# A change to a kernel

A Trainium2 kernel in raw Bass. Each change is traced through the code before it is run; then its result is given, and at the end why.

## The inputs

From the reference program:

~~~python
kernel_name = 'mk_recurrent_d1_jaxref_r8_8d5eb6'
~~~

The reference program's inputs, by name, type and shape:

~~~text
L0_attn_hidden_states: float32 [2, 1024, 512]
L0_attn_W_in: float32 [2048, 512]
L0_attn_conv_w: float32 [1024, 4]
L0_attn_conv_b: float32 [1024]
L0_attn_W_x: float32 [64, 1024]
L0_attn_W_dt: float32 [1024, 32]
L0_attn_b_dt: float32 [1024]
L0_attn_A_log: float32 [1024, 16]
L0_attn_D: float32 [1024]
L0_attn_W_out: float32 [512, 1024]
L0_ffn_gate_w: float32 [512, 8]
L0_ffn_expert_w: float32 [8, 512, 512]
~~~

## The kernel

This version passes the check below. Parts that the changes do not touch are left out, as marked.

~~~python
from contextlib import ExitStack
import concourse.bass as bass
from concourse import mybir
F32 = mybir.dt.float32
I32 = mybir.dt.int32
ALU = mybir.AluOpType
ACT = mybir.ActivationFunctionType
AX_X = mybir.AxisListType.X
P = 128
BATCH, SEQ, H = 2, 1024, 512
D_IN, N, K, R, E = 1024, 16, 4, 32, 8
TOK = BATCH * SEQ
TC = 512
NCH = TOK // TC
PER_ROW = SEQ // TC
NT = D_IN // P
HK = H // P
TT = TC // P
NG = 4
NQ = N // NG
CH = P // NG
NR = P // CH
UNITS = NR * NQ
SSM = R + 2 * N
ONES_ROW = 64
RMS_EPS, LN_EPS = 1e-6, 1e-5
LNEXP, SILU = "natural_log_exp_and_others", "silu_and_others"
TILES = NCH * NT
QUADS = NQ * TILES
RING = 4
REP = 16 * NR
RT = SEQ // P
SLOTS = 2 * RT + E - 1
ROWS = SLOTS * P
POOL_QUADS = {k: (0, 1, 2) if 1 < k < 14 else () for k in range(16)}
SLOT_STEPS = {2: (None, 0), 3: (1, 2), 4: (3, 4), 5: (5, 6), 6: (7, 8), 7: (9, 10),
              8: (11, 12), 9: (13, 14), 10: (15, 16), 11: (17, 18), 12: (19, 20), 13: (21, 22)}
EARLY_X = {3: 1, 4: 3, 5: 5, 6: 7}
LATE_X = {2: 0, 3: 2, 4: 4, 5: 6}
def slots_at(c, t):
    return SLOT_STEPS.get(NT * (c % PER_ROW) + t, (None, None))
def early_x(c, t):
    return EARLY_X.get(t) if c < NCH - 1 else None
def late_x(c, t):
    return LATE_X.get(t) if c < NCH - 1 else None
def pool_pairs(m):
    return sum(on_pool(k) for k in range(m))
def on_pool(m):
    return m % NQ in POOL_QUADS.get(m // NQ % (PER_ROW * NT), ())
def dve_pairs(m):
    return m - pool_pairs(m)
def kept_states(m):
    c, rest = divmod(m, NQ * NT)
    kept = 2 * NQ * NT * ((c + 1) // 2)
    return kept + (2 * rest if c % PER_ROW < PER_ROW - 1 else 0)
def scan_moe(nc, x, wx_in, wg_in, wdt_in, wxp, wring, gate_w, means, a_log, conv_w, conv_b, d_skip,
             token_ids, route_consts, bc_dram, rep_rows, xn_rows, xnT_rows, order, slot_rows, s_rows, out):
    with ExitStack() as ctx:
        def sb(name, *shape, dtype=F32):
            return ctx.enter_context(nc.sbuf_tensor(name, [P, *shape], dtype))
        def ps(name, *shape):
            return ctx.enter_context(nc.psum_tensor(name, [P, *shape], F32))
        def sem(name):
            return ctx.enter_context(nc.semaphore(name))
# ... lines 65 to 112 left out
        before, ones, slot_no = consts[:, 0:P], consts[:, P:2 * P], consts[:, 2 * P:2 * P + SLOTS]
# ... lines 114 to 121 left out
        def x_bank(j):
            return (x_ps[:, :], sc[:, 2, :], sc[:, 3, :])[j % 3] if j < NT else x_ps[:, :]
        def padded(j):
            if j >= NT or j % 3 == 0:
                return x_pad[:, :]
            return drive[:, 1 + j % 3, 0:2, :].rearrange("p r t -> p (r t)")[:, 0:TC + K - 1]
        def out_bank(c, i):
            if c < NCH - 1:
                return x_ps[:, :] if i % 2 == 0 else f_ps[:, :]
            return (x_ps[:, :], dt_ps[:, :], f_ps[:, :], sc[:, 0, :])[i]
        def gate_bank(c, t):
            return x_ps if t == NT - 1 and c < NCH - 1 else dt_ps
        def residual(c, i):
            return w_ring[:, 1, i, :] if c < NCH - 1 else b_all[:, i, :]
        def xn_part(c, h):
            return xnT[:, c, h, :] if c < 2 else later_xnT[:, c - 2, h, :]
# ... lines 138 to 196 left out
        def column(t, q, r):
            return t * UNITS + q * NR + r
        def low_done(eng, m):
            if on_pool(m):
                eng.wait_ge(pool_ok, pool_pairs(m + 1))
            else:
                eng.wait_ge(low_ok, dve_pairs(m + 1))
        def drives_done(eng, count):
            eng.wait_ge(first_ok, 2)
            if count > 1:
                eng.wait_ge(drive_ok, count - 1)
        def rep_landed(eng, k):
            for h in range(2):
                eng.wait_ge(s_rep[k % 2][h], REP // 2 * (k // 2 + 1))
        @block.sync
        def _(sp):
# ... lines 213 to 220 left out
                sp.dma_start(dst, src).then_inc(s_const, 16)
            for g in range(1, NCH):
                for i in range(TT):
                    sp.dma_start(x_in[:, g * TT + i, :], x_t[g * TT + i]).then_inc(s_x[g], 16)
            def load_w_g(n):
                if n:
                    sp.wait_ge(g_mm, n)
                sp.dma_start(w_g[:, :, :], wg_in[n % NT]).then_inc(s_wg, 16)
            def load_w_x(j):
                if j > NT:
                    sp.wait_ge(x_mm, j)
                sp.dma_start(w_x[:, :, :], wx_in[j % NT]).then_inc(s_wx, 16)
            load_w_g(0)
            sp.dma_start(w_dt[:, :, :], wdt_in.rearrange("t p m -> p t m")).then_inc(s_wdt, 16)
            load_w_x(NT)
            sp.wait_ge(tok_zero, 1)
            for b in range(BATCH):
                sp.dma_start(order[b].rearrange("(p j) o -> p (j o)", p=P),
                             slot_tok[:, SLOTS * b:SLOTS * (b + 1)]).then_inc(s_zero, 16)
            for k in range(16):
                sp.wait_ge(xn_ok, k + 1)
                sp.dma_start(xn_rows[P * k:P * (k + 1), :], x_in[:, k, :]).then_inc(s_xn, 16)
            for c in range(2, NCH):
                sp.wait_ge(tr_ev, TT * (c + 1))
                sp.dma_start(xnT_rows[c - 2], later_xnT[:, c - 2, :, :]).then_inc(s_stage, 16)
            def load_order(b):
                sp.wait_ge(s_scat[b], 16 * 2 * RT)
                sp.dma_start(slot_tok[:, SLOTS * b:SLOTS * (b + 1)],
                             order[b].rearrange("(j p) o -> p (j o)", p=P),
                             allow_slow_non_contiguous=True).then_inc(s_list, 16)
            def load_expert(b, j):
                if j >= SLOTS:
                    return
                if j >= 2:
                    sp.wait_ge(f_mm, SLOTS * b + j - 1)
                row = sp.value_load(e_row[0:1, SLOTS * b + j:SLOTS * b + j + 1], min_val=0, max_val=P * (E - 1))
                sp.dma_start(w_ring[:, j % 2, :, :], w_rows[bass.ds(row, P), :, :]).then_inc(s_wr[j % 2], 16)
            def load_xnT(c):
                sp.wait_ge(g_mm, NT * (c - 1))
                sp.wait_ge(s_stage, 16 * (NCH - 2))
                sp.dma_start(xnT[:, c % 2, :, :], xnT_rows[c - 2]).then_inc(s_xnT, 16)
            def spread(k):
                sp.wait_ge(s_dtu, 16 * (k + 1))
                if k >= 2:
                    sp.wait_ge(decay_ok, UNITS * (k - 1))
                    drives_done(sp, NQ * (k - 1))
                for r in range(NR):
                    rows = rep_rows[k % 2, CH * r:CH * (r + 1), :].rearrange("c (o f) -> c o f", o=1)
                    sp.dma_start(rep[:, k % 2, r, :, :].rearrange("p k t -> p (k t)"),
                                 rows.broadcast_to([CH, NG, 2 * TC])).then_inc(s_rep[k % 2][r // 2], 16)
            def store_rows(c):
                sp.wait_ge(dtin_ok, c + 1)
                sp.dma_start(bc_dram[c], dt_in[R:R + 2 * N, :]).then_inc(s_bc0, 16)
            def spread_rows(c, q, k, dst, done):
                rows = bc_dram[c, k:k + N, :].rearrange("(o g q) t -> q o g t", o=1, q=NQ)[q]
                sp.dma_start(dst[:, q, :], rows.broadcast_to([CH, NG, TC])).then_inc(done[q], 16)
            def spread_b(c, q):
                if q == 0:
                    sp.wait_ge(s_bc0, 16 * (c + 1))
                if c:
                    drives_done(sp, NQ * (NT * c - 1) + q + 1)
                spread_rows(c, q, 0, b_all, s_b)
            def spread_c(c, q):
                if c:
                    m = NQ * (NT * c - 1) + q
                    low_done(sp, m)
                    sp.wait_ge(high_ok, m + 1)
                spread_rows(c, q, N, c_all, s_c)
            def store(c, i):
                k = TT * c + i
                sp.wait_ge(o_add, k + 1)
                sp.dma_start(out_t[k], moe[:, i, :]).then_inc(s_out[i], 16)
            def load_kept(c):
                b = c // PER_ROW
                sp.wait_ge(f_mm, SLOTS * (b + 1))
                sp.wait_ge(s_keep, 16 * TT * (b + 1))
                sp.dma_start(w_ring[:, 0, :, :], s_rows[b].rearrange("(i p) h -> p i h", p=P)).then_inc(s_s, 16)
            def load_residual(c):
                rows = x[TC * c:TC * (c + 1), :].rearrange("(i p) h -> p i h", p=P)
                if c == NCH - 1:
                    drives_done(sp, QUADS)
                    sp.dma_start(b_all[:, :, :], rows).then_inc(s_res[c], 16)
                    return
                if c % PER_ROW:
                    sp.wait_ge(o_add, TT * c)
                sp.dma_start(w_ring[:, 1, :, :], rows).then_inc(s_res[c], 16)
            store_rows(0)
            for q in range(NQ):
                spread_b(0, q)
            sp.wait_ge(s_xn, 16 * 16)
            sp.wait_ge(tr_mm, 16)
            spread(0)
            for q in range(NQ):
                spread_c(0, q)
            for n in range(TILES):
                c, t = divmod(n, NT)
                b, even = c // PER_ROW, c % PER_ROW == 0
                first_slot, second_slot = slots_at(c, t)
                if n == 3:
                    for half in range(2):
                        sp.dma_start(w_out[:, HK * half:HK * (half + 1), :], wring[E + half]).then_inc(s_wo, 16)
                chunk_end = t == NT - 1 and c < NCH - 1
                if not even and t == NT - 2:
                    load_kept(c - 1)
                    load_residual(c - 1)
                if chunk_end:
                    store_rows(c + 1)
                    for q in range(NQ):
                        spread_b(c + 1, q)
                    spread_c(c + 1, 0)
                if c and t == 0:
                    spread_c(c, 2)
                    spread_c(c, 3)
                if early_x(c, t) is not None and early_x(c, t) < NT - 1:
                    load_w_x(NT * (c + 1) + early_x(c, t) + 1)
                if n + 1 < TILES:
                    load_w_g(n + 1)
                    spread(n + 1)
                if even and t == 1:
                    if c:
                        sp.wait_ge(o_mul, TT * (c - 1))
                        load_residual(c - 1)
                    load_order(b)
                    load_expert(b, 0)
                if even and t == 2:
                    if c:
                        sp.wait_ge(o_add, TT * c)
                    load_expert(b, 1)
                if c and t == 1 and c + 1 < NCH:
                    load_xnT(c + 1)
                if first_slot is not None:
                    load_expert(b, first_slot + 2)
                if chunk_end:
                    spread_c(c + 1, 1)
                if late_x(c, t) is not None:
                    load_w_x(NT * (c + 1) + late_x(c, t) + 1)
                if early_x(c, t) == NT - 1 and c + 2 < NCH:
                    load_w_x(NT * (c + 2))
                if second_slot is not None:
                    load_expert(b, second_slot + 2)
                if not even and t == NT - 1:
                    for i in range(TT):
                        store(c - 1, i)
                if c and even and t == 2:
                    for i in range(TT):
                        store(c - 1, i)
            load_residual(NCH - 1)
            for i in range(TT):
                store(NCH - 1, i)
            for i in range(TT):
                sp.wait_ge(s_out[i], 16 * NCH)
        @block.gpsimd
        def _(pool):
            pool.memset(ident_i[:, :], 0.0).then_inc(id_zero, 1)
            pool.wait_ge(id_zero, 1)
            pool.affine_select(out=ident[:, :], in_=ident_i[:, :], compare_op=ALU.not_equal, fill=1.0, base=0,
                               pattern=[[-1, P]], channel_multiplier=1).then_inc(id_ok, 1)
            pool.memset(slot_tok[:, :], 0).then_inc(tok_zero, 1)
            def put_in_order(b, lo, hi):
                for k in range(RT * b + lo, RT * b + hi):
                    for row in (row1, row2):
                        pool.indirect_dma_start(order[b][:, :], bass.IndirectOffsetOnAxis(ap=row[:, k:k + 1], axis=0),
                                                tok_ids[:, k:k + 1], None).then_inc(s_scat[b], 16)
            def puts_at(n, q):
                if n == 0:
                    return 0, (0, 0, 1, 3)[q], (0, 1, 3, 4)[q]
                if n == 1:
                    return 0, NQ + q, NQ + q + 1
                if n < 6 and q in (0, 2):
                    return 1, 2 * (n - 2) + q // 2, 2 * (n - 2) + q // 2 + 1
                return 0, 0, 0
            def gather_slot(b, j):
                if j is None:
                    return
                m = SLOTS * b + j
                if b and j == 0:
                    pool.wait_ge(comb_ok, TT * (PER_ROW * b - 1) + 1)
                if m:
                    pool.wait_ge(xt_mm, m)
                if j == 0:
                    pool.wait_ge(s_list, 16 * (b + 1))
                pool.indirect_dma_start(x_slot[:, :], None, xn_rows[:, :],
                                        bass.IndirectOffsetOnAxis(ap=slot_tok[:, m:m + 1], axis=0)).then_inc(s_gx, 16)
            def gather_pairs(c, lo, hi):
                b = c // PER_ROW
                if lo == 0:
                    pool.wait_ge(s_ys, 16 * SLOTS * (b + 1))
                    pool.wait_ge(s_keep, 16 * TT * (b + 1))
                    pool.wait_ge(comb_ok, TT * c)
                for i in range(lo, hi):
                    k = TT * c + i
                    if c:
                        pool.wait_ge(s_out[i], 16 * c)
                    for dst, row in ((moe[:, i, :], row1), (second[i], row2)):
                        pool.indirect_dma_start(dst, None, slot_rows[b][:, :],
                                                bass.IndirectOffsetOnAxis(ap=row[:, k:k + 1], axis=0)).then_inc(s_pair[i], 16)
            def drives(m):
                n, q = divmod(m, NQ)
                if n >= TILES:
                    return
                c, t = divmod(n, NT)
                if m >= RING:
                    pool.wait_ge(sum_ok, m - RING + 1)
                if q == 0 or m == 1:
                    rep_landed(pool, n)
                if t == 0:
                    pool.wait_ge(s_b[q], 16 * (c + 1))
                pool.tensor_tensor(drive[:, m % RING, :, :], rep[:, n % 2, :, 1, :],
                                   b_all[:, q:q + 1, :].broadcast_to([P, NR, TC]), ALU.mult).then_inc(drive_ok, 1)
            def low_products(m):
                n, q = divmod(m, NQ)
                if not on_pool(m):
                    return
                c, t = divmod(n, NT)
                pool.wait_ge(scan_ok, NR * m + 2)
                if c % PER_ROW < PER_ROW - 1:
                    pool.wait_ge(state_ok, kept_states(m) + 1)
                if t == 0:
                    pool.wait_ge(s_c[q], 16 * (c + 1))
                pool.tensor_tensor(drive[:, m % RING, 0:2, :], drive[:, m % RING, 0:2, :],
                                   c_all[:, q:q + 1, :].broadcast_to([P, 2, TC]), ALU.mult).then_inc(pool_ok, 1)
            def add_residual(c, i):
                k = TT * c + i
                pool.wait_ge(o_mul, k + 1)
                pool.wait_ge(s_res[c], 16)
                pool.tensor_tensor(moe[:, i, :], moe[:, i, :], residual(c, i), ALU.add).then_inc(o_add, 1)
            pool.wait_ge(conv_ok, NT)
            drives(1)
            for n in range(TILES):
                c, t = divmod(n, NT)
                b, even = c // PER_ROW, c % PER_ROW == 0
                first_slot, second_slot = slots_at(c, t)
                after_odd, after_even = c and even and t == 0, not even and t == NT - 2
                added = c - 1 if (c and even and t == 1) or (not even and t == NT - 1) else None
                drives(NQ * n + 2)
                low_products(NQ * n)
                if after_odd or after_even:
                    gather_pairs(c - 1, 0, 2)
                put_in_order(*puts_at(n, 0))
                gather_slot(b, second_slot)
                drives(NQ * n + 3)
                low_products(NQ * n + 1)
                if after_odd or after_even:
                    gather_pairs(c - 1, 2, TT)
                if n == 0:
                    pool.wait_ge(slot_ok, 1)
                    pool.wait_ge(s_const, 16 * 9)
                    pool.wait_ge(s_zero, 16 * BATCH)
                put_in_order(*puts_at(n, 1))
                drives(NQ * n + 4)
                low_products(NQ * n + 2)
                put_in_order(*puts_at(n, 2))
                if added is not None:
                    add_residual(added, 0)
                if c and even and t == 2:
                    add_residual(c - 1, 3)
                drives(NQ * n + 5)
                low_products(NQ * n + 3)
                put_in_order(*puts_at(n, 3))
                if added is not None:
                    add_residual(added, 1)
                    add_residual(added, 2)
                    if not even:
                        add_residual(added, 3)
                gather_slot(b, slots_at(c, t + 1)[0] if n + 1 < TILES else None)
                if c == NCH - 1 and t == NT - 1:
                    gather_pairs(c, 0, TT)
            for i in range(TT):
                add_residual(NCH - 1, i)
        @block.scalar
        def _(act):
            links = [0]
            for i in range(TT // 2, TT):
                act.dma_start(x_in[:, i, :], x_t[i]).then_inc(s_x0[i], 16)
            act.preload_act_table_set(LNEXP)
            def link(ins):
                links[0] += 1
                ins.then_inc(act_link, 1)
                act.wait_ge(act_link, links[0])
            def copy_transposed(tiles):
                for k in tiles:
                    act.wait_ge(tr_mm, k + 1)
                    c, j = divmod(k, TT)
                    to = xnT[:, c, :, :] if c < 2 else later_xnT[:, c - 2, :, :]
                    act.copy(to[:, :, P * j:P * (j + 1)],
                             sc[:, k % 2, :].rearrange("p (k t) -> p k t", k=HK)).then_inc(tr_ev, 1)
            def copy_x(j):
                c, t = divmod(j, NT)
                kept = j - 2 if j < NT else j
                if kept > 0:
                    act.wait_ge(conv_ok, kept)
                    act.wait_ge(halo_ok, kept)
                pad = halo[:, t, :] if c % PER_ROW else no_halo[:, :]
                act.activation(padded(j)[:, 0:K - 1], pad, ACT.Copy).then_inc(pad_ok, 1)
                act.wait_ge(x_mm, j + 1)
                act.copy(padded(j)[:, K - 1:], x_bank(j)).then_inc(x_ev, 1)
                act.wait_ge(pad_ok, j + 1)
                act.wait_ge(x_ev, j + 1)
                act.activation(x_bank(j), padded(j)[:, 0:TC], ACT.Identity, scale=cw[:, t * K:t * K + 1],
                               bias=cb[:, t:t + 1]).then_inc(tap_ok, 1)
                act.activation(halo[:, t, :], padded(j)[:, TC:TC + K - 1], ACT.Copy).then_inc(halo_ok, 1)
            def silu_x(j):
                c, t = divmod(j, NT)
                act.wait_ge(conv_ok, j + 1)
                act.activation(xy[:, c % 2, t, :], xy[:, c % 2, t, :], ACT.Silu).then_inc(x_ok, 1)
            act.wait_ge(ln_v, 1)
            link(act.activation(nl[:, 0:TT], nv[:, 0:TT], ACT.Ln))
            act.activation(nr[:, 0:TT], nl[:, 0:TT], ACT.Exp, scale=-0.5).then_inc(ln_r, 1)
            copy_transposed(range(TT))
            act.wait_ge(s_const, 16 * 9)
            act.activation(a_neg[:, :], a_neg[:, :], ACT.Exp).then_inc(a_exp, 1)
            for t in range(3):
                copy_x(t)
            act.wait_ge(ln_v, 2)
            link(act.activation(nl[:, TT:], nv[:, TT:], ACT.Ln))
            act.activation(nr[:, TT:], nl[:, TT:], ACT.Exp, scale=-0.5).then_inc(ln_r, 1)
            act.preload_act_table_set(SILU)
            silu_x(0)
            silu_x(1)
            for t in range(3, NT):
                copy_x(t)
                if t == NT - 1:
                    copy_transposed(range(TT, 6))
                silu_x(t - 1)
            copy_transposed(range(6, 10))
            silu_x(NT - 1)
            def softplus(k):
                act.wait_ge(dt_mm, k + 1)
                if k:
                    act.wait_ge(dt_ok, k)
                act.activation(t_e[:, :], dt_ps[:, :], ACT.Abs).then_inc(abs_ok, 1)
                act.wait_ge(abs_ok, k + 1)
                act.activation(t_e[:, :], t_e[:, :], ACT.Exp, scale=-1.0).then_inc(exp_ok, 1)
                act.wait_ge(exp_ok, k + 1)
                act.activation(t_w[:, :], t_e[:, :], ACT.Identity, bias=1.0)
                act.activation(t_l[:, :], t_e[:, :], ACT.Ln, bias=1.0).then_inc(ln_ok, 1)
            def keep_dt(k):
                act.wait_ge(dt_ok, k + 1)
                if k:
                    act.wait_ge(s_dtu, 16 * k)
                act.copy(dt, dt_ps[:, :]).then_inc(dt_cp, 1)
            def keep_states(m, h):
                n, q = divmod(m, NQ)
                c, t = divmod(n, NT)
                if c % PER_ROW == PER_ROW - 1:
                    return
                lo = column(t, q, 2 * h)
                if h == 0 and on_pool(m):
                    last = drive[:, m % RING, 0:2, TC - 1]
                else:
                    last = sc[:, 2 * h:2 * h + 2, TC - 1]
                act.activation(state[:, lo:lo + 2], last, ACT.Copy).then_inc(state_ok, 1)
# ... lines 573 to 593 left out
            def copy_slot_T(b, j):
                if j is None:
                    return
                m = SLOTS * b + j
                act.wait_ge(xt_mm, m + 1)
                if m:
                    act.wait_ge(f_mm, m)
                if b and j == 0:
                    act.wait_ge(comb_ok, TT * (PER_ROW * b - 1) + 2)
                act.copy(xT_slot[:, :, :], f_ps[:, :].rearrange("p (k t) -> p k t", k=HK)).then_inc(xt_ev, 1)
            def copy_slot_y(b, j):
                if j is None:
                    return
                m = SLOTS * b + j
                act.wait_ge(f_mm, m + 1)
                if m:
                    act.wait_ge(s_ys, 16 * m)
                if b and j == 0:
                    act.wait_ge(comb_ok, TT * (PER_ROW * b - 1) + 3)
                act.copy(y_slot[:, :], f_ps[:, :]).then_inc(f_ev, 1)
            def store_slot(b, j):
                if j is None:
                    return
                m = SLOTS * b + j
                act.wait_ge(f_ev, m + 1)
                act.dma_start(slot_rows[b][P * j:P * (j + 1), :], y_slot[:, :]).then_inc(s_ys, 16)
            def copy_out(c, i):
                act.wait_ge(o_mm, TT * c + i + 1)
                if c:
                    act.wait_ge(s_out[i], 16 * c)
                act.copy(moe[:, i, :], x_ps[:, :]).then_inc(s_ev, 1)
            def store_out(c, i):
                b = c // PER_ROW
                act.wait_ge(s_ev, TT * b + i + 1)
                act.dma_start(s_rows[b][P * i:P * (i + 1), :], moe[:, i, :]).then_inc(s_keep, 16)
            def keep_rows(k):
                act.wait_ge(dt_cp, k + 1)
                act.wait_ge(dt_ok, k + 1)
                if k >= 2:
                    rep_landed(act, k - 2)
                act.dma_start(rep_rows[k % 2], dtu[:, :, :].rearrange("p k t -> p (k t)")).then_inc(s_dtu, 16)
            def diagonal(n):
                if n:
                    act.wait_ge(skip_mm, n)
                act.activation(diag[:, :], ident[:, :], ACT.Copy, scale=dsk[:, n % NT:n % NT + 1]).then_inc(diag_ok, 1)
            def silu_gate(n):
                c, t = divmod(n, NT)
                act.wait_ge(g_mm, n + 1)
                if n:
                    act.wait_ge(gated, n)
                act.activation(gate[:, :], gate_bank(c, t)[:, :], ACT.Silu).then_inc(g_ok, 1)
            def scale_first(c):
                if c == 0:
                    act.wait_ge(prob_ok, 1)
                for i in range(TT):
                    act.wait_ge(s_pair[i], 16 * 2 * (c + 1))
                    act.activation(moe[:, i, :], moe[:, i, :], ACT.Copy,
                                   scale=p1[:, TT * c + i:TT * c + i + 1]).then_inc(scaled, 1)
            def silu_moe(c, lo, hi):
                act.wait_ge(comb_ok, TT * c + hi)
                act.activation(moe[:, lo:hi, :], moe[:, lo:hi, :], ACT.Silu).then_inc(moe_ok, hi - lo)
            def rms(c):
                act.wait_ge(ssm_mm, c + 1)
                if c:
                    act.wait_ge(dt_ok, NT * c)
                act.activation(t_e[0:SSM, :], dt_ps[0:SSM, :], ACT.Square).then_inc(sq_ok, 1)
            def rms_root(c):
                act.wait_ge(mean_mm, c + 1)
                link(act.activation(t_w[0:SSM, :], x_ps[0:SSM, :], ACT.Ln, bias=eps[0:SSM, 0:1]))
                act.activation(t_w[0:SSM, :], t_w[0:SSM, :], ACT.Exp, scale=-0.5).then_inc(ssm_r, 1)
# ... lines 664 to 747 left out
        def _(dve):
            links = [0]
            def link(ins):
                links[0] += 1
                ins.then_inc(dve_link, 1)
                dve.wait_ge(dve_link, links[0])
            def newton(v, r, t):
                link(dve.tensor_tensor(t, v, r, ALU.mult))
                link(dve.tensor_tensor(t, t, r, ALU.mult))
                link(dve.tensor_scalar(t, t, -0.5, 1.5, ALU.mult, ALU.add))
                link(dve.tensor_tensor(r, r, t, ALU.mult))
# ... lines 759 to 762 left out
            def spreads(g):
                if g:
                    dve.wait_ge(s_x[g], 16 * TT)
                for k in range(g * TT, (g + 1) * TT):
                    if g == 0:
                        dve.wait_ge(s_x0[k], 16)
                    dve.bn_stats(stats[:, k, :], x_in[:, k, :]).then_inc(dve_link, 1)
                    links[0] += 1
            def variances(lo, hi):
                dve.wait_ge(dve_link, links[0])
                for k in range(lo, hi):
                    dve.bn_aggr(mv[:, k, :], stats[:, k, :]).then_inc(dve_link, 1)
                    links[0] += 1
                dve.wait_ge(dve_link, links[0])
                dve.tensor_scalar(nv[:, lo:hi], mv[:, lo:hi, 1], LN_EPS, None, ALU.add).then_inc(ln_v, 1)
            def normalise(tiles):
                for k in tiles:
                    dve.tensor_scalar(x_in[:, k, :], x_in[:, k, :], mv[:, k, 0:1], nr[:, k:k + 1],
                                      ALU.subtract, ALU.mult).then_inc(xn_ok, 1)
            def roots(count, lo, hi):
                dve.wait_ge(ln_r, count)
                newton(nv[:, lo:hi], nr[:, lo:hi], nt_[:, lo:hi])
# ... lines 785 to 792 left out
            def route_ranks(lo, hi):
                if lo == 0:
                    dve.wait_ge(lg_mm, 1)
                    link(dve.tensor_copy(logit[:, :, :].rearrange(per_chunk, j=TT),
                                         y_ps[:, :].rearrange("p (j c f) -> p c j f", c=NCH, f=CH)[:, :, :, 0:E]))
                    link(dve.tensor_reduce(m1, logit[:, :, :], AX_X, ALU.max))
                    link(dve.memset(rank[:, :, :], 0.0))
                for e in range(lo, hi):
                    if e:
                        dve.tensor_tensor(cmp_[:, :, 0:e], logit[:, :, e:e + 1].broadcast_to([P, 16, e]),
                                          logit[:, :, 0:e], ALU.is_gt).then_inc(dve_link, 1)
                        links[0] += 1
                    dve.tensor_tensor(cmp_[:, :, e:E], logit[:, :, e:e + 1].broadcast_to([P, 16, E - e]),
                                      logit[:, :, e:E], ALU.is_ge).then_inc(dve_link, 1)
                    links[0] += 1
                    dve.wait_ge(dve_link, links[0])
                    link(dve.tensor_tensor(rank[:, :, :], rank[:, :, :], cmp_[:, :, :], ALU.add))
                if hi < E:
                    return
                link(dve.tensor_tensor(logit[:, :, :], logit[:, :, :],
                                       m1.rearrange("p (t o) -> p t o", o=1).broadcast_to([P, 16, E]),
                                       ALU.subtract))
                dve.sem_inc(lg_d, 1)
                link(dve.tensor_scalar(first[:, :, :], rank[:, :, :], 1.0, None, ALU.is_le))
                link(dve.tensor_scalar(both[:, :, :], rank[:, :, :], 2.0, None, ALU.is_le))
                dve.sem_inc(pick_ok, 1)
            def route_rows():
                dve.wait_ge(pos_mm, 1)
                earlier = f_ps[:, 0:128].rearrange("p (t e) -> p t e", e=E)
                in_tile = f_ps[:, 128:256].rearrange("p (b j e) -> p b j e", j=RT, e=E)
                ah = ahead[:, :, :].rearrange(per_row, j=RT)
                link(dve.memset(ahead[:, :, :], 0.0))
                for j in range(1, RT):
                    link(dve.tensor_tensor(ah[:, :, j, :], ah[:, :, j - 1, :], in_tile[:, :, j - 1, :], ALU.add))
                link(dve.tensor_tensor(count[:, :, :], ah[:, :, RT - 1, :], in_tile[:, :, RT - 1, :], ALU.add))
                link(dve.tensor_scalar(tiles[:, :, :], count[:, :, :], 0.0, None, ALU.is_gt))
                for j in range(1, RT):
                    link(dve.scalar_tensor_tensor(out=tiles[:, :, :], in0=count[:, :, :], scalar=float(P * j),
                                                  in1=tiles[:, :, :], op0=ALU.is_gt, op1=ALU.add))
                link(dve.memset(tile0[:, :, :], 0.0))
                for e in range(1, E):
                    link(dve.tensor_tensor(tile0[:, :, e], tile0[:, :, e - 1], tiles[:, :, e - 1], ALU.add))
                link(dve.tensor_tensor(tile1[:, :, :], tile0[:, :, :], tiles[:, :, :], ALU.add))
                link(dve.tensor_tensor(pos[:, :, :], ahead[:, :, :], earlier, ALU.add))
                for b in range(BATCH):
                    link(dve.scalar_tensor_tensor(out=pos[:, RT * b:RT * (b + 1), :],
                                                  in0=tile0[:, b:b + 1, :].broadcast_to([P, RT, E]), scalar=float(P),
                                                  in1=pos[:, RT * b:RT * (b + 1), :], op0=ALU.mult, op1=ALU.add))
                link(dve.tensor_tensor(both[:, :, :], both[:, :, :], first[:, :, :], ALU.subtract))
                for pick, r, row in ((first, r1, row1), (both, r2, row2)):
                    link(dve.tensor_tensor(sel[:, :, :], pick[:, :, :], pos[:, :, :], ALU.mult))
                    link(dve.tensor_reduce(r, sel[:, :, :], AX_X, ALU.add))
                    link(dve.tensor_copy(row[:, :], r))
                for b in range(BATCH):
                    link(dve.tensor_tensor(past[:, b, :, :], tile1[:, b:b + 1, :].broadcast_to([P, SLOTS, E]),
                                           slot_no.rearrange("p (j o) -> p j o", o=1).broadcast_to([P, SLOTS, E]),
                                           ALU.is_le))
                link(dve.tensor_reduce(e_no, past.rearrange("p b j e -> p (b j) e"), AX_X, ALU.add))
                link(dve.tensor_scalar(e_no, e_no, float(E - 1), float(P), ALU.min, ALU.mult))
                link(dve.tensor_copy(e_row[:, :], e_no))
                dve.sem_inc(slot_ok, 1)
            def route_weights():
                dve.wait_ge(lg_e, 1)
                for pick, e_sum in ((first, e1), (both, e2)):
                    link(dve.tensor_tensor(sel[:, :, :], pick[:, :, :], logit[:, :, :], ALU.mult))
                    link(dve.tensor_reduce(e_sum, sel[:, :, :], AX_X, ALU.add))
                link(dve.tensor_tensor(r1, e1, e2, ALU.add))
                link(dve.reciprocal(r1, r1))
                link(dve.tensor_tensor(p1[:, :], e1, r1, ALU.mult))
                dve.tensor_tensor(p2[:, :], e2, r1, ALU.mult).then_inc(prob_ok, 1)
            def convolve(j):
                c, t = divmod(j, NT)
                dve.wait_ge(tap_ok, j + 1)
                if c == 1:
                    dve.wait_ge(s_stage, 16 * (NCH - 2))
                    dve.wait_ge(lgT_mm, 1)
                if c >= 2:
                    dve.wait_ge(o_mm, TT * (c - 1))
                for k in range(1, K):
                    tap = dve.scalar_tensor_tensor(out=x_bank(j) if k < K - 1 else xy[:, c % 2, t, :], in0=padded(j)[:, k:k + TC],
                                                   scalar=cw[:, t * K + k:t * K + k + 1], in1=x_bank(j),
                                                   op0=ALU.mult, op1=ALU.add)
                    if k < K - 1:
                        link(tap)
                    else:
                        tap.then_inc(conv_ok, 1)
            spreads(1)
            dve.wait_ge(a_exp, 1)
            dve.tensor_scalar(a_neg[:, :], a_neg[:, :], -1.0, None, ALU.mult).then_inc(a_ok, 1)
            spreads(2)
            convolve(0)
            spreads(3)
            variances(TT, NCH * TT)
            convolve(1)
            roots(2, TT, NCH * TT)
            dve.wait_ge(dve_link, links[0])
            convolve(2)
            normalise(range(TT, 2 * TT))
            convolve(3)
            normalise(range(2 * TT, 3 * TT))
            convolve(4)
            normalise(range(3 * TT, 4 * TT))
            for t in range(5, NT):
                convolve(t)
            def step_sizes(k):
                c, t = divmod(k, NT)
                dve.wait_ge(ln_ok, k + 1)
                link(dve.scalar_tensor_tensor(out=dt_ps[:, :], in0=dt_ps[:, :], scalar=0.0, in1=t_e[:, :],
                                              op0=ALU.max, op1=ALU.add))
                link(dve.scalar_tensor_tensor(out=dt_ps[:, :], in0=t_w[:, :], scalar=-1.0, in1=dt_ps[:, :],
                                              op0=ALU.add, op1=ALU.subtract))
                dve.tensor_tensor(dt_ps[:, :], t_l[:, :], dt_ps[:, :], ALU.subtract).then_inc(sp_ok, 1)
                dve.wait_ge(sp_ok, k + 1)
                dve.wait_ge(x_ok, k + 1)
                if k:
                    dve.wait_ge(s_dtu, 16 * k)
                dve.tensor_tensor(u, dt_ps[:, :], xy[:, c % 2, t, :], ALU.mult).then_inc(dt_ok, 1)
            def scans(m, h):
                n, q = divmod(m, NQ)
                c, t = divmod(n, NT)
                if m == 0:
                    dve.wait_ge(first_ok, h + 1)
                elif h == 0:
                    drives_done(dve, m + 1)
                follows = c % PER_ROW > 0
                if follows:
                    dve.wait_ge(state_ok, kept_states(m - NQ * NT) + h + 1)
                for r in (2 * h, 2 * h + 1):
                    lo = column(t, q, r)
                    to = drive[:, m % RING, r, :] if h == 0 and on_pool(m) else sc[:, r, :]
                    dve.wait_ge(decay_ok, NR * m + r + 1)
                    dve.tensor_tensor_scan(to, sc[:, r, :], drive[:, m % RING, r, :],
                                           state[:, lo:lo + 1] if follows else 0.0,
                                           ALU.mult, ALU.add).then_inc(scan_ok, 1)
            def products(m, h):
                n, q = divmod(m, NQ)
                c, t = divmod(n, NT)
                dve.wait_ge(scan_ok, NR * m + 2 * h + 2)
                if t == 0:
                    dve.wait_ge(s_c[q], 16 * (c + 1))
                dve.tensor_tensor(drive[:, m % RING, 2 * h:2 * h + 2, :], sc[:, 2 * h:2 * h + 2, :],
                                  c_all[:, q:q + 1, :].broadcast_to([P, 2, TC]),
                                  ALU.mult).then_inc(high_ok if h else low_ok, 1)
            def low(m):
                scans(m, 0)
                if not on_pool(m):
                    products(m, 0)
            def high(m):
                scans(m, 1)
                products(m, 1)
            def gate_tile(n):
                c, t = divmod(n, NT)
                dve.wait_ge(sum_ok, NQ * (n + 1))
                dve.wait_ge(g_ok, n + 1)
                dve.tensor_tensor(xy[:, c % 2, t, :], y_ps[:, :], gate[:, :], ALU.mult).then_inc(gated, 1)
            def combine(c):
                for i in range(TT):
                    k = TT * c + i
                    dve.wait_ge(scaled, k + 1)
                    dve.scalar_tensor_tensor(out=moe[:, i, :], in0=second[i], scalar=p2[:, k:k + 1], in1=moe[:, i, :],
                                             op0=ALU.mult, op1=ALU.add).then_inc(comb_ok, 1)
            def out_tile(c, i):
                k = TT * c + i
                dve.wait_ge(o_mm, k + 1)
                dve.wait_ge(moe_ok, k + 1)
                if c % PER_ROW == 0:
                    dve.wait_ge(s_s, 16 * (c // PER_ROW + 1))
                s_part = w_ring[:, 0, i, :] if c % PER_ROW == 0 else out_bank(c, i)
                dve.tensor_tensor(moe[:, i, :], s_part, moe[:, i, :], ALU.mult).then_inc(o_mul, 1)
            def rms(c):
                dve.wait_ge(ssm_r, c + 1)
                r, mean, tmp = t_w[0:SSM, :], x_ps[0:SSM, :], t_l[0:SSM, :]
                link(dve.scalar_tensor_tensor(out=mean, in0=mean, scalar=RMS_EPS, in1=r, op0=ALU.add, op1=ALU.mult))
                link(dve.tensor_tensor(mean, mean, r, ALU.mult))
                link(dve.scalar_tensor_tensor(out=tmp, in0=mean, scalar=-3.0, in1=r, op0=ALU.add, op1=ALU.mult))
                if c:
                    dve.wait_ge(s_bc0, 16 * c)
                    dve.wait_ge(dt_mm, NT * c)
                dve.scalar_tensor_tensor(out=dt_in[0:SSM, :], in0=tmp, scalar=-0.5, in1=dt_ps[0:SSM, :],
                                         op0=ALU.mult, op1=ALU.mult).then_inc(dtin_ok, 1)
            rms(0)
            step_sizes(0)
            route_ranks(0, E)
            dve.wait_ge(s_b[0], 16)
            dve.wait_ge(conv_ok, NT)
            for h in range(2):
                dve.wait_ge(s_rep[0][h], REP // 2)
                dve.tensor_tensor(drive[:, 0, 2 * h:2 * h + 2, :], rep[:, 0, 2 * h:2 * h + 2, 1, :],
                                  b_all[:, 0:1, :].broadcast_to([P, 2, TC]), ALU.mult).then_inc(first_ok, 1)
                scans(0, h)
                products(0, h)
                if h == 0:
                    route_rows()
            route_weights()
            for n in range(TILES):
                c, t = divmod(n, NT)
                m = NQ * n
                early, late = early_x(c, t), late_x(c, t)
                chunk_end = t == NT - 1 and c < NCH - 1
                rms_tile = t == NT - 2 and c < NCH - 1
                even = c % PER_ROW == 0
                after_odd, after_even = c and even, not even
                if n:
                    low(m)
                    high(m)
                else:
                    step_sizes(1)
                if n:
                    gate_tile(n - 1)
                if chunk_end:
                    step_sizes(n + 1)
                low(m + 1)
                if early is not None:
                    convolve(NT * (c + 1) + early)
                if after_odd and t == 2:
                    out_tile(c - 1, 3)
                high(m + 1)
                low(m + 2)
                if after_odd and t == 1:
                    out_tile(c - 1, 0)
                high(m + 2)
                if late is not None:
                    convolve(NT * (c + 1) + late)
                if after_odd and t == 1:
                    out_tile(c - 1, 1)
                if after_even and t == NT - 1:
                    out_tile(c - 1, 0)
                    out_tile(c - 1, 1)
                low(m + 3)
                if (after_odd and t == 0) or (after_even and t == NT - 2):
                    combine(c - 1)
                if after_even and t == NT - 1:
                    out_tile(c - 1, 2)
                    out_tile(c - 1, 3)
                high(m + 3)
                if after_odd and t == 1:
                    out_tile(c - 1, 2)
                if rms_tile:
                    rms(c + 1)
                elif n + 2 < TILES:
                    step_sizes(n + 2)
            gate_tile(TILES - 1)
            combine(NCH - 1)
            for i in range(TT):
                out_tile(NCH - 1, i)
        @block.tensor
        def _(pe):
            pe.wait_ge(id_ok, 1)
            def transposes(tiles):
                for k in tiles:
                    pe.wait_ge(xn_ok, k + 1)
                    if k >= 2:
                        pe.wait_ge(tr_ev, k - 1)
                    for h in range(HK):
                        last = pe.transpose(sc[:, k % 2, P * h:P * (h + 1)], x_in[:, k, P * h:P * (h + 1)],
                                            ident[:, :])
                    last.then_inc(tr_mm, 1)
            def router_logits():
                for h in range(HK):
                    for c in range(NCH):
                        last = pe.matmul(f_ps[CH * c:CH * (c + 1), :], w_gate[:, h, :],
                                         xn_part(c, h), start=(h == 0), stop=(h == HK - 1))
                last.then_inc(lgT_mm, 1)
            def turn_logits():
                pe.wait_ge(lgT_ok, 1)
                for j in range(TT):
                    last = pe.transpose(y_ps[:, P * j:P * (j + 1)], logit_T[:, P * j:P * (j + 1)], ident[:, :])
                last.then_inc(lg_mm, 1)
            def count_pairs():
                pe.wait_ge(pick_ok, 1)
                for k, m in enumerate((before, ones)):
                    last = pe.matmul(f_ps[:, P * k:P * (k + 1)], m, both[:, :, :].rearrange("p t e -> p (t e)"),
                                     start=True, stop=True)
                last.then_inc(pos_mm, 1)
            def project_x(j, w):
                c, t = divmod(j, NT)
                for h in range(HK):
                    last = pe.matmul(x_bank(j), w(h), xnT[:, c % 2, h, :],
                                     start=(h == 0), stop=(h == HK - 1))
                last.then_inc(x_mm, 1)
            def next_x(j):
                c, t = divmod(j, NT)
                pe.wait_ge(s_wx, 16 * (j - NT + 1))
                pe.wait_ge(conv_ok, j)
                if t == 0:
                    pe.wait_ge(dtin_ok, c)
                    if c >= 2:
                        pe.wait_ge(s_xnT, 16 * (c - 1))
                    if c >= 2 and c % PER_ROW == 0:
                        pe.wait_ge(s_ev, TT * (c // PER_ROW))
                    elif c >= 2:
                        pe.wait_ge(o_mul, TT * (c - 1))
                project_x(j, lambda h: w_x[:, h, :])
            def add_ssm(c, t):
                pe.wait_ge(x_ok, NT * c + t + 1)
                mm = pe.matmul(dt_ps[0:SSM, :], w_ssm[:, t, :], xy[:, c % 2, t, :], start=(t == 0), stop=(t == NT - 1))
                if t == NT - 1:
                    mm.then_inc(ssm_mm, 1)
            def means_of(c):
                pe.wait_ge(sq_ok, c + 1)
                pe.wait_ge(x_ok, NT * (c + 1))
                pe.matmul(x_ps[0:SSM, :], mean_w[0:SSM, :], t_e[0:SSM, :], start=True, stop=True).then_inc(mean_mm, 1)
            def step_sizes(k):
                c, t = divmod(k, NT)
                if t == 0:
                    pe.wait_ge(dtin_ok, c + 1)
                if k:
                    pe.wait_ge(dt_ok, k)
                    pe.wait_ge(dt_cp, k)
                if k >= 2:
                    pe.wait_ge(g_ok, k - 1)
                pe.wait_ge(s_wdt, 16)
                pe.matmul(dt_ps[:, :], w_dt[:, t, :], dt_in[:, :], start=True, stop=True).then_inc(dt_mm, 1)
            def gate_in(n):
                c, t = divmod(n, NT)
                pe.wait_ge(s_wg, 16 * (n + 1))
                if n:
                    pe.wait_ge(g_ok, n)
                if gate_bank(c, t) is x_ps:
                    pe.wait_ge(dtin_ok, c + 2)
                else:
                    pe.wait_ge(dt_ok, min(n + 2, TILES))
                    pe.wait_ge(dt_cp, min(n + 2, TILES))
                for h in range(HK):
                    mm = pe.matmul(gate_bank(c, t)[:, :], w_g[:, h, :], xnT[:, c % 2, h, :],
                                   start=(h == 0), stop=(h == HK - 1))
                mm.then_inc(g_mm, 1)
            def turn_slot(b, j):
                if j is None:
                    return
                m = SLOTS * b + j
                pe.wait_ge(s_gx, 16 * (m + 1))
                if m:
                    pe.wait_ge(f_ev, m)
                if b and j == 0:
                    pe.wait_ge(o_mul, TT * PER_ROW * b)
                for h in range(HK):
                    last = pe.transpose(f_ps[:, P * h:P * (h + 1)], x_slot[:, P * h:P * (h + 1)], ident[:, :])
                last.then_inc(xt_mm, 1)
            def expert(b, j):
                if j is None:
                    return
                m = SLOTS * b + j
                loads = ((SLOTS + 1) // 2 if j % 2 == 0 else SLOTS // 2) * b + j // 2 + 1
                pe.wait_ge(s_wr[j % 2], 16 * loads)
                pe.wait_ge(xt_ev, m + 1)
                for h in range(HK):
                    last = pe.matmul(f_ps[:, :], xT_slot[:, h, :], w_ring[:, j % 2, h, :],
                                     start=(h == 0), stop=(h == HK - 1))
                last.then_inc(f_mm, 1)
            def skip(n):
                c, t = divmod(n, NT)
                pe.wait_ge(diag_ok, n + 1)
                if n:
                    pe.wait_ge(gated, n)
                pe.matmul(y_ps[:, :], diag[:, :], xy[:, c % 2, t, :], start=True, stop=False).then_inc(skip_mm, 1)
            def sums(m):
                low_done(pe, m)
                pe.wait_ge(high_ok, m + 1)
                for r in range(NR):
                    last = pe.matmul(y_ps[CH * r:CH * (r + 1), :], stack[:, :], drive[:, m % RING, r, :],
                                     start=False, stop=(m % NQ == NQ - 1))
                last.then_inc(sum_ok, 1)
            def out_tile(c, i, lo=0, hi=NT):
                k, b = TT * c + i, c // PER_ROW
                if k == 0:
                    pe.wait_ge(s_wo, 16 * 2)
                pe.wait_ge(gated, NT * c + hi)
                if c % PER_ROW == 0:
                    if i == 0:
                        pe.wait_ge(g_ok, NT * (c + 1))
                    else:
# ... lines 1165 to 1204 left out
            transposes(range(10, 16))
            step_sizes(0)
            pe.wait_ge(tr_ev, NCH * TT)
            router_logits()
            turn_logits()
            step_sizes(1)
            count_pairs()
            pe.wait_ge(stack_ok, 1)
            for n in range(TILES):
# ... lines 1214 to 1220 left out
                if chunk_end:
                    step_sizes(n + 1)
                if n:
                    sums(m - 1)
# ... lines 1225 to 1241 left out
                elif n + 2 < TILES:
                    step_sizes(n + 2)
                if c and even and t == 0:
                    out_tile(c - 1, 1)
# ... lines 1246 to 1267 left out
def kernel(**inputs):
# ... lines 1269 to 1307 left out
    aps = [nc.dram_tensor(k, a.shape, I32 if a.dtype == np.int32 else F32, kind="ExternalInput").ap()
           for k, a in arrays.items()]
    bc = nc.dram_tensor("bc_rows", (NCH, 2 * N, TC), F32, kind="Internal").ap()
    rep_rows = nc.dram_tensor("rep_rows", (2, P, 2 * TC), F32, kind="Internal").ap()
    xn_rows = nc.dram_tensor("xn_rows", (TOK, H), F32, kind="Internal").ap()
    xnT_rows = nc.dram_tensor("xnT_rows", (NCH - 2, P, HK, TC), F32, kind="Internal").ap()
    order = [nc.dram_tensor(f"order{b}", (ROWS, 1), I32, kind="Internal").ap() for b in range(BATCH)]
    slot_rows = [nc.dram_tensor(f"slot_rows{b}", (ROWS, H), F32, kind="Internal").ap() for b in range(BATCH)]
    s_rows = [nc.dram_tensor(f"s_rows{b}", (TC, H), F32, kind="Internal").ap() for b in range(BATCH)]
    out = nc.dram_tensor("out", (TOK, H), F32, kind="ExternalOutput").ap()
# ... lines 1318 to 1321 left out
~~~

## The check

Each version is built for the chip and then run in the instruction-level simulator with its race detector on. The run must end, and the outputs must be finite and agree with the reference within bounds. A version can fail by a data race, a semaphore race, a deadlock, NaN or inf, wrong values, a read of memory that it has not written, or a refusal by the build. The simulator fills memory that was never written with NaN and refuses most reads of bytes that still belong to an earlier tile.

## Change 1, to the kernel above

~~~diff
--- before.py
+++ after.py
@@ -383,9 +383,9 @@
                                                 tok_ids[:, k:k + 1], None).then_inc(s_scat[b], 16)
             def puts_at(n, q):
                 if n == 0:
-                    return 0, (0, 0, 1, 3)[q], (0, 1, 3, 4)[q]
-                if n == 1:
-                    return 0, NQ + q, NQ + q + 1
+                    return 0, (0, 0, 3, 5)[q], (0, 3, 5, 7)[q]
+                if n == 1 and q == 0:
+                    return 0, RT - 1, RT
                 if n < 6 and q in (0, 2):
                     return 1, 2 * (n - 2) + q // 2, 2 * (n - 2) + q // 2 + 1
                 return 0, 0, 0
@@ -973,6 +973,7 @@
             rms(0)
             step_sizes(0)
             route_ranks(0, E)
+            step_sizes(1)
             dve.wait_ge(s_b[0], 16)
             dve.wait_ge(conv_ok, NT)
             for h in range(2):
@@ -995,8 +996,6 @@
                 if n:
                     low(m)
                     high(m)
-                else:
-                    step_sizes(1)
                 if n:
                     gate_tile(n - 1)
                 if chunk_end:
~~~

### Trace

1. The diff, in order.
 - Hunk 1, `puts_at`: changes which (batch, lo, hi) ranges of token tiles Pool scatters through `put_in_order`. It touches DRAM `order[b]`, `row1`, `row2`, `tok_ids` and `s_scat[b]`.
 - Hunk 2: DVE calls `step_sizes(1)` after `route_ranks(0, E)`. It touches `dt_ps`, `t_e`, `t_w`, `t_l`, `u`, `sp_ok` and `dt_ok`.
 - Hunk 3: the `else: step_sizes(1)` in trip n = 0 is removed, so the call count stays one.

2. Hunk 1, trip n = 0. q = 0 gives (0, 0), nothing. q = 1 gives tiles 0..2, q = 2 tiles 3..4, q = 3 tiles 5..6. The first scatter is at q = 1, after `pool.wait_ge(slot_ok, 1)`, `pool.wait_ge(s_const, 16 * 9)` and `pool.wait_ge(s_zero, 16 * BATCH)`. `row1`, `row2` and the initial contents of `order` are therefore ready. Seven tiles, two DMAs each: `s_scat[0]` = 224.

3. Trip n = 1. q = 0 returns `0, RT - 1, RT`, so tile 7 goes to batch 0 and `s_scat[0]` = 256, exactly what `load_order(0)` awaits. The old `if n == 1` returned for every q; the new test has `and q == 0`. What do q = 1, 2, 3 return? For q = 1 and q = 3, `if n < 6 and q in (0, 2)` is false and (0, 0, 0) is returned. For q = 2 it is true: 2 * (1 - 2) + 1 = -1 and -1 + 1 = 0, so the result is (1, -1, 0).

4. `put_in_order(1, -1, 0)` runs `range(RT * b + lo, RT * b + hi)` = range(7, 8), which is not empty. With k = 7 it sends two scatters, by `row1[:, 7:8]` and `row2[:, 7:8]`, into `order[1]`, each incrementing `s_scat[1]`. These are batch 0's last tile's positions and token ids in batch 1's list.

5. Trips n = 2..5 give batch 1: n = 2 tiles 0 and 1, n = 3 tiles 2 and 3, n = 5 tiles 6 and 7. Eight tiles, 16 DMAs, 256. With the stray pair the total is 18 DMAs and 288. `load_order(1)` still waits for `16 * 2 * RT` = 256.

6. Are writes into `order[1]` still disjoint? Within one batch, `pos` is the expert's tile offset plus tokens ahead, so rows are distinct. Batch 0's tile 7 occupies late positions of its experts' segments. Batch 1 numbers its segments from the same origin, and 2048 pairs fill most of 23 * 128 = 2944 rows. Some of the stray 256 positions almost certainly coincide with batch 1 rows. No Pool wait on `s_scat[1]` separates the scatters. The Trainium skill's DMA page states that two DMAs through the same engine are not ordered in their writes and that only the completion semaphore orders them. Hence there is a write-write conflict at n = 2.

7. Does the read side close it? `load_order(1)` is reached at n = 17 and reads all of `order[1]` after 256 of 288. The last scatters are at n = 5, k = 15. SP has by then waited for `f_mm` 23 in `load_kept(0)` at n = 14, behind gathers that Pool issued after them. This leaves a count that does not match the wait: 288 increments against 256. It stands behind step 6 in program order.

8. Would values alone fail? If writes land in issue order, batch 1 overwrites shared rows, and leftovers sit in padding slots whose ids are valid tokens of batch 0. Those slot rows are never fetched by batch 1's `row1`/`row2`. Wrong numbers therefore need an adverse completion order.

9. Hunks 2 and 3: can the earlier `step_sizes(1)` deadlock? It needs `ln_ok` 2, hence `dt_mm` 2. PE runs `turn_logits()`, `step_sizes(1)`, `count_pairs()`, and its `step_sizes(1)` needs `dt_ok` 1 and `dt_cp` 1. DVE has supplied `dt_ok` through `step_sizes(0)`, and `lg_mm` comes before it. `count_pairs` needs `pick_ok`, already sent by `route_ranks`. `x_ok` 2 comes from `silu_x(1)` far earlier. `s_dtu` 16 comes from `keep_rows(0)`. ScalarE's order of `softplus(1)` against the decays is left out (decays); no cycle appears in the printed lines.

10. Is `u` safe in the moved call? `dve.wait_ge(s_dtu, 16 * k)` with k = 1 holds its write until the first row store has landed. In `dt_ps`, `softplus(1)` finishes its reads before `ln_ok` 2, and the DVE operations are linked by waits. The new neighbours, `route_ranks` before and the first drive after, use other buffers. This part closes on the printed lines.

11. Ranking. The stray scatter in trip n = 1, q = 2 occurs on every schedule. Its first consequence is an unordered overlap with batch 1's scatters in `order[1]`; the loose 256-of-288 wait follows at `load_order(1)`. A data race on `order[1]` is the leading forecast, and a deadlock in the unseen ScalarE order a lesser one.

Verdict before the run: it fails with a data race (chance of passing: 7 in 100).

### Result

The version failed with a data race.

~~~text
RaceCondition: Single-core race (core 0)
WRITE(order1) without proper synchronization with prior op WRITE(order1) that updates s_scat1 to 32, but this WRITE only waited on s_scat1 >= 0. Both are SDMA packets (numbered per (queue, engine) ring, over the whole run, in the order their producers registered them): prior is packet #17 on SWDGE queue 0 (qPoolDynamic) engine 9; current is packet #18 on SWDGE queue 0 (qPoolDynamic) engine 0: different SDMA engines of one queue, and nothing but a waited semaphore orders packets across engines. Remedy: wait the earlier DMA's semaphore before issuing the later one, or keep every packet of one de [cut]
Prior Instruction I-1406 :  PL DMACopy out=[dt.int32@order1_set:[[1, 2944], [1, 1]]] in=[dt.int32@tok_ids_set+7:[[16, 128], [1, 1]], dt.int32@row2_set+7:[[16, 128], [1, 1]], R[Pool_last_index_1404]] queue=qPoolDynamic mode=Copy oob_is_err=True cce_op=AluOpType.bypass single_packet=False ant_dge_precooked=False  update:S[s_scat1]+=16
Current Instruction I-1416 :  PL DMACopy out=[dt.int32@order1_set:[[1, 2944], [1, 1]]] in=[dt.int32@tok_ids_set+8:[[16, 128], [1, 1]], dt.int32@row1_set+8:[[16, 128], [1, 1]], R[Pool_last_index_1414]] queue=qPoolDynamic mode=Copy oob_is_err=True cce_op=AluOpType.bypass single_packet=False ant_dge_precooked=False  update:S[s_scat1]+=16
~~~

## Trying a fix

Steps 3 to 6 found this fault. The prior I-1406 is the stray pair's second scatter, with `row2` and `tok_ids` at 7, into `order1`; the current I-1416 is batch 1's own first, at tile 8. The repair must keep trip n = 1 out of the batch 1 branch.

~~~diff
--- before.py
+++ after.py
@@ -387,5 +387,5 @@
                 if n == 1 and q == 0:
                     return 0, RT - 1, RT
-                if n < 6 and q in (0, 2):
+                if 1 < n < 6 and q in (0, 2):
                     return 1, 2 * (n - 2) + q // 2, 2 * (n - 2) + q // 2 + 1
                 return 0, 0, 0
~~~

Trip n = 1 now scatters only tile 7 of batch 0 at q = 0, and q = 1, 2, 3 scatter nothing. Both batches total 16 DMAs, the 256 that `load_order` awaits, and each writes its own distinct rows. The remaining risk is the moved `step_sizes(1)` on DVE: the left-out ScalarE order might make it wait on something that comes after the first scans. The printed waits show no such cycle, so a pass is likely. Chance of passing: 85 in 100.

The patched version passed the check.

The pass confirms the repair in the simulator; the patched version was not run on a chip. The patch cures the fault by removing the two stray scatters, adds no wait and keeps every part of the change. The run shows no deadlock from the moved `step_sizes(1)`, which no run tested apart from the new ranges. Its pass speaks for the drawn inputs alone; that the rows scattered within one batch are distinct for any input rests on how `pos` is computed.

## Why change 1 failed

The rule that decides the case is in the skill's DMA page: nothing orders DMAs across engines, and only a waited completion semaphore does. Scatters into one list carry no such wait, so they are safe only while their `pos` rows are distinct, which holds within one batch. Before the change, `if n == 1` returned for every q, so no tile of batch 0 could reach `order[1]`. That shared rows made this pair a conflict is likely; the message prints no rows.

A chip could be harmed too (not run): a stray id may land last in a shared row.

The trace in hindsight. The forecast was right. Step 3 decided it by evaluating the fall-through at n = 1, q = 2, and step 4 turned that into a non-empty range. The message confirms both. Step 7's mismatch, 288 increments against a wait for 256, is absent from the patched version. The doubt in step 9, which rested on left-out ScalarE lines, is settled for the simulator: the patched version keeps the moved `step_sizes(1)`. Step 6's overlap of rows was an estimate, and the message fits it without printing rows.

To carry over. When a range table with chained conditions is narrowed, evaluate every (n, q) the old branch used to catch in the branches below it; a negative `lo` added to `RT * b` can still give a non-empty range belonging to another batch. Then recount the increments against the exact wait.
